# A change to a kernel

A Trainium2 kernel in raw Bass. Each change is traced through the code before it is run; then its result is given, and at the end why.

## The inputs

From the reference program:

~~~python
kernel_name = 'mk_adj_preln_d2_adj_r2_5f3689'
~~~

The reference program's inputs, by name, type and shape:

~~~text
x: float32 [4096, 128]
adj: float32 [4096, 4096]
L0_gnn_weight: float32 [128, 128]
L0_gnn_bias: float32 [128]
L1_gnn_context: float32 [4096, 256]
L1_gnn_W_common: float32 [128, 256]
L1_gnn_w_left: float32 [128]
L1_gnn_b_left: float32 []
L1_gnn_w_right: float32 [128]
L1_gnn_b_right: float32 []
~~~

## The kernel

This version passes the check below. Parts that the changes do not touch are left out, as marked.

~~~python
from contextlib import ExitStack
import concourse.bass as bass
from concourse import mybir
F32 = mybir.dt.float32
F16 = mybir.dt.float16
BF16 = mybir.dt.bfloat16
I8 = mybir.dt.int8
ALU = mybir.AluOpType
ACT = mybir.ActivationFunctionType
AX_X = mybir.AxisListType.X
RMAX = bass.bass_isa.ReduceOp.max
P = 128
Q = 32
NQ = P // Q
L = 4
CH = L * P
XSLOTS = 4
HB = 2
HALVES = L // HB
TSLOTS = 4
MIN_NORM2 = 1e-30
MAX_NORM = 1.0 - 1e-5
ARTANH_RIM = 6.103033822758835
ARTANH_CLIP = 1.0 - 1e-7
LN_EPS = 1e-5
SLOPE = 0.2
SCALE = 4096.0
class Steps:
    def __init__(self, eng, sem, base=0):
        self.eng, self.sem, self.base, self.n = eng, sem, base, 0
    def __call__(self, ins):
        self.n += 1
        ins.then_inc(self.sem, 1)
        self.eng.wait_ge(self.sem, self.base + self.n)
def bass_two_graph_layers(nc, x, adj, weight, bias, context, w_common, w_left, b_left, w_right, b_right, out):
    N, D = x.shape
    C = context.shape[1]
    NK = N // P
    NC = N // CH
    TH = NC * HALVES
    GW = 2 * D + 2
    assert D == P and NC % 2 == 0 and NC >= 4 and w_common.shape == (P, C)
    with ExitStack() as ctx:
        def sb(name, shape, dt):
            return ctx.enter_context(nc.sbuf_tensor(name, shape, dt))
        def sem(name):
            return ctx.enter_context(nc.semaphore(name))
        mask = sb("mask", [P, NC, NK, CH], I8)
        h2_room = sb("h2_room", [P, NK * D * 4], I8)
        room = sb("room", [P, NK * D * 4 + XSLOTS * CH * L * 4 + TSLOTS * CH * 4], I8)
# ... lines 51 to 55 left out
        r_col = sb("r_col", [P, NK], F32)
# ... lines 57 to 60 left out
        post = sb("post", [P, 64], F32)
        stats = sb("stats", [P, L, 6], F32)
        mv = sb("mv", [P, L, 2], F32)
        powers = sb("powers", [P, 2 * L], F32)
        def view(tensor, offset, shape, dt):
            size = {F32: 4, F16: 2, BF16: 2}[dt]
            n = 1
            for s in shape:
                n *= s
            v = tensor[:, offset:offset + n * size].bitcast(dt)
            if len(shape) == 2:
                v = v.rearrange("p (a b) -> p a b", a=shape[0])
            if len(shape) == 3:
                v = v.rearrange("p (a b c) -> p a b c", a=shape[0], b=shape[1])
            return v
        o = 0
        xt = view(room, o, [NK, D], F32)
        o += NK * D * 4
        loaded = view(room, o, [XSLOTS, L * NQ, L * Q], F32)
        o += XSLOTS * CH * L * 4
        turned = view(room, o, [TSLOTS, CH], F32)
        o = 0
        G = [None, None]
        for w in (0, 1):
            G[w] = view(room, o, [NK, GW], F16)
            o += NK * GW * 2
        pos = view(room, o, [2, L, CH], BF16)
        o += 2 * L * CH * 2
        neg = view(room, o, [2, L, CH], BF16)
        o += 2 * L * CH * 2
        edge = view(room, o, [2, HB, CH], BF16)
        o += 2 * HB * CH * 2
        nl_even = view(room, o, [CH], F32)
        h2 = view(h2_room, 0, [NK, D], F32)
        o = 0
        nl_odd = view(h2_room, o, [CH], F32)
        o += CH * 4
        summed = view(h2_room, o, [L, GW], F32)
        o += L * GW * 4
        neg_part = view(h2_room, o, [2, GW], F32)
        o += 2 * GW * 4
        y = view(h2_room, o, [L, D], F32)
        o += L * D * 4
        x1k = view(h2_room, o, [L, D], F32)
        nl = [nl_even, nl_odd]
        scratch = mask[:, :, :, :].rearrange("p c k i -> p (c k i)")
        place = [NK * CH]
        def tmp(shape):
            n = 4
            for d in shape:
                n *= d
            place[0] += n
            assert place[0] <= NC * NK * CH
            return view(scratch, place[0] - n, shape, F32)
        x_in, h, mx, cx = tmp([NK, D]), tmp([NK, D]), tmp([NK, D]), tmp([NK, C])
        W_in, WT, WTb, b_colv, hb_colv = tmp([D]), tmp([D]), tmp([1]), tmp([1]), tmp([1])
        bias_b, hb, b_sq = tmp([D]), tmp([D]), tmp([D])
# ... lines 118 to 122 left out
        ps = ctx.enter_context(nc.psum_tensor("ps", [P, 8, 512], F32))
# ... lines 124 to 127 left out
        ps_mb = ps[:, 4, 0:NK]
        ps_W, ps_v = ps[:, 5, 0:P + 1], ps[:, 5, P + 4:P + 8]
        ps_lr = ps[:, 5, 256:256 + 2 * NK]
        ps_cxT = [ps[:, 6, :], ps[:, 7, :]]
        ps_nl = ps[:, 4, 128:128 + P]
        nl_dram = nc.dram_tensor("neg_left", (NK, P), F32, kind="Internal").ap()
        weights_in, context_weights_in = sem("weights_in"), sem("context_weights_in")
        x_in_sem, cx_in = [sem(f"x_loaded_{l}") for l in range(L)], [sem(f"context_loaded_{l}") for l in range(L)]
        zeroed, ident_made, powers_made = sem("ident_zeroed"), sem("ident_made"), sem("powers_made")
        adj_in = [sem(f"adj_loaded_{s}") for s in range(XSLOTS)]
        block_turned, block_multiplied, half_signed = sem("block_turned"), sem("block_multiplied"), sem("half_signed")
        dve_step, split_step, pool_step = sem("dve_step"), sem("split_step"), sem("pool_step")
        bias_summed, bias_powers, bias_tanh, bias_ready = (sem("bias_summed"), sem("bias_powers"), sem("bias_tanh"),
                                                           sem("bias_ready"))
        small_turned, wt_copied, wtb_made = sem("small_turned"), sem("wt_copied"), sem("wtb_made")
        var0_ready, rstd0_ready, affine_ready, h_ready = (sem("var0_ready"), sem("rstd0_ready"), sem("affine_ready"),
                                                          sem("h_ready"))
        hT_turned, hT_copied, h_squared = sem("hT_turned"), sem("hT_copied"), sem("h_squared")
        mx_done, mx_squared, mx_copied = sem("mx_done"), sem("mx_squared"), sem("mx_copied")
        roots_asked, roots_done = sem("roots_asked"), sem("roots_done")
        act_asked, act_done = sem("act_asked"), sem("act_done")
# ... lines 149 to 156 left out
        relu_ready, u_squared, relu_squared = sem("relu_ready"), sem("u_squared"), sem("relu_squared")
        sums_ready, norms_ready = sem("sums_ready"), sem("norms_ready")
        shrunk_ready, tanh_ready = sem("shrunk_ready"), sem("tanh_ready")
        xk_loaded, x1_ready, x1_stored = sem("xk_loaded"), sem("x1_ready"), sem("x1_stored")
        var_ready, std_ready, norm2_ready, h2_ready = (sem("var_ready"), sem("std_ready"), sem("norm2_ready"),
                                                       sem("h2_ready"))
        nl_loaded = [sem("nl_loaded_even"), sem("nl_loaded_odd")]
        weight_cols = sem("weight_cols")
        head_ready, rest_ready, rest0_ready = sem("head_ready"), sem("rest_ready"), sem("rest0_ready")
        edge_ready, parts_ready, parts_used = sem("edge_ready"), sem("parts_ready"), sem("parts_used")
        rows_summed, neg_scaled, rows_taken = sem("rows_summed"), sem("neg_scaled"), sem("rows_taken")
        recip_ready, summed_read = sem("recip_ready"), sem("summed_read")
        y_relu, rest0_scaled = sem("y_relu"), sem("rest0_scaled")
        x1_loaded, y_ready, out_stored = sem("x1_loaded"), sem("y_ready"), sem("out_stored")
        def nodes(t):
            return t.rearrange("(s b l q) d -> s b q l d", b=NQ, l=L, q=Q)
        x_n, out_n = nodes(x), nodes(out)
        x_l, cx_l = (t.rearrange("(s b l q) d -> l b q s d", b=NQ, l=L, q=Q) for t in (x, context))
        adj_n = adj.rearrange("(s r p) (g b j) -> s g b p r j", r=CH // Q, p=Q, b=NQ, j=L * Q)
        def pick(view_, c):
            if isinstance(c, int):
                return view_[c]
            v = view_[bass.ds(c, 1)]
            names = "abdefg"[:len(v.shape) - 1]
            return v.rearrange(f"z {' '.join(names)} -> (z {names[0]}) {' '.join(names[1:])}")
        def chunked(eng, chunk):
            chunk(0, 0)
            chunk(1, 1)
            with eng.Fori(1, NC // 2) as pair:
                chunk(pair * 2, 0)
                chunk(pair * 2 + 1, 1)
        def cols(t, start, n):
            return t[:, start:start + n] if isinstance(start, int) else t[:, bass.ds(start, n)]
        def nl_count(c, parity):
            if isinstance(c, int):
                return 16 * (c // 2 + 1)
            return c * 8 + (8 if parity else 16)
        def by_l(t, l, j=None):
            v = t.rearrange("p (s l) d -> p l s d", l=L)[:, l]
            return v if j is None else v[:, j * L:(j + 1) * L]
        def cols_l(t, l, j=None):
            v = t.rearrange("p (s l) -> p l s", l=L)[:, l]
            return v if j is None else v[:, j * L:(j + 1) * L]
        groups = [(u // 2, u % 2, [L * s + u // 2 for s in range(L * (u % 2), L * (u % 2) + L)])
                  for u in range(NK // L)]
        NG = len(groups)
        assert NK // L // 2 == L
        block = ctx.enter_context(nc.Block())
        @block.sync
        def _(sp):
            for t, src, into in ((x_in, x_l, x_in_sem), (cx, cx_l, cx_in)):
                for l in range(L):
                    for b in range(NQ):
                        sp.dma_start(by_l(t, l)[b * Q:(b + 1) * Q], src[l, b]).then_inc(into[l], 16)
            def store_x1(p):
                sp.wait_ge(x1_ready, p + 1)
                os = pick(out_n, p)
                for b in range(NQ):
                    sp.dma_start(os[b], xk[b * Q:(b + 1) * Q]).then_inc(x1_stored, 16)
            def load_x(p):
                if not (isinstance(p, int) and p == 0):
                    sp.wait_ge(x1_stored, p * (16 * NQ))
                    sp.wait_ge(h2_ready, p)
                xs = pick(x_n, p)
                for b in range(NQ):
                    sp.dma_start(xk[b * Q:(b + 1) * Q], xs[b]).then_inc(xk_loaded, 16)
            def load(c, _):
                rows = pick(adj_n, c)
                for g in range(NC):
                    if not (isinstance(c, int) and c == 0 and g < XSLOTS):
                        sp.wait_ge(block_turned, c * NK + L * (g - XSLOTS + 1))
                    for b in range(NQ):
                        sp.dma_start(loaded[b * Q:(b + 1) * Q, g % XSLOTS], rows[g, b]).then_inc(
                            adj_in[g % XSLOTS], 16)
                    if g == 1 and not (isinstance(c, int) and c < 2):
                        store_x1(c - 2)
                    if g == 3 and not (isinstance(c, int) and c < 1):
                        load_x(c - 1)
            chunked(sp, load)
            store_x1(NC - 2)
            load_x(NC - 1)
            def neg_left_row(c, parity):
                sp.dma_start(nl[parity], (nl_dram[c * L:(c + 1) * L] if isinstance(c, int) else
                                          nl_dram[bass.ds(c * L, L)]).rearrange("(a l) p -> a (l p)", a=1)
                             .broadcast_to([P, CH])).then_inc(nl_loaded[parity], 16)
            def rows_out(p):
                os = pick(out_n, p)
                for b in range(NQ):
                    sp.dma_start(x1k[b * Q:(b + 1) * Q], os[b]).then_inc(x1_loaded, 16)
                sp.wait_ge(y_ready, p + 1)
                for b in range(NQ):
                    sp.dma_start(os[b], y[b * Q:(b + 1) * Q]).then_inc(out_stored, 16)
            def chunk_of_phase_2(c, parity):
                sp.wait_ge(parts_ready, c * TH - TH)
                neg_left_row(c, parity)
                rows_out(c - 2)
            sp.wait_ge(nl_stored, 16)
            sp.wait_ge(block_multiplied, NC * NK)
            sp.wait_ge(half_signed, NC * TH)
            neg_left_row(0, 0)
            store_x1(NC - 1)
            sp.wait_ge(x1_stored, NC * 16 * NQ)
            sp.wait_ge(rest_ready, NK)
            sp.wait_ge(rest0_ready, NC)
            neg_left_row(1, 1)
            with sp.Fori(1, NC // 2) as pair:
# ... lines 263 to 265 left out
            rows_out(NC - 1)
            sp.wait_ge(out_stored, NC * 16 * NQ)
        @block.gpsimd
        def _(pool):
# ... lines 270 to 282 left out
            def power(dst, src, exponent):
                n = src.shape[1]
                return nc.gpsimd.tensor_tensor(dst, src, exponent.broadcast_to([P, n]), ALU.pow)
            pool.wait_ge(bias_summed, 1)
            power(post[:, 1:2], post[:, 0:1], root)
            power(post[:, 3:4], post[:, 0:1], inv_root).then_inc(bias_powers, 1)
            for l in range(L):
                pool.wait_ge(var0_ready, l + 1)
# ... lines 291 to 301 left out
            pool.wait_ge(rmax_part, 1)
            nc.gpsimd.partition_all_reduce(post[:, 63:64], post[:, 62:63], P, RMAX).then_inc(rmax_all, 1)
            pool.wait_ge(nl_copied, 1)
            pool.dma_start(nl_dram, nlT[0:NK, :]).then_inc(nl_stored, 16)
            def norms(p):
                pool.wait_ge(sums_ready, p + 1)
                nc.gpsimd.tensor_tensor(post[:, 8:16], post[:, 0:8], powers[:], ALU.pow).then_inc(norms_ready, 1)
            def inverse_std(p):
                pool.wait_ge(var_ready, p + 1)
                nc.gpsimd.tensor_tensor(post[:, 48:52], post[:, 40:44], powers[:, 0:L], ALU.pow).then_inc(std_ready, 1)
            with pool.Fori(0, NC - 1) as p:
                norms(p)
# ... lines 314 to 318 left out
            for g in range(NC):
# ... lines 320 to 326 left out
                pool.wait_ge(head_ready, 2 * L * (g + 1))
                nc.gpsimd.tensor_tensor(G[0][:, ks, D:2 * D], scaled, G[0][:, ks, 0:D], ALU.subtract).then_inc(
                    rest0_ready, 1)
                if g == 0:
                    inverse_std(NC - 1)
            def last_steps(c, parity):
                step = Steps(pool, pool_step, c)
                pool.wait_ge(recip_ready, c + 1)
                if not (isinstance(c, int) and c == 0):
                    pool.wait_ge(out_stored, c * (16 * NQ))
                step(nc.gpsimd.tensor_tensor(y, summed[:, :, 0:D], summed[:, :, D:2 * D], ALU.add))
                ins = nc.gpsimd.tensor_tensor(y, y, post[:, 52:52 + L].unsqueeze(2).broadcast_to([P, L, D]), ALU.mult)
                ins.then_inc(summed_read, 1)
                pool.wait_ge(y_relu, c + 1)
                pool.wait_ge(x1_loaded, c * (16 * NQ) + 16 * NQ)
                nc.gpsimd.tensor_tensor(y, y, x1k, ALU.add).then_inc(y_ready, 1)
            chunked(pool, last_steps)
        @block.tensor
        def _(pe):
# ... lines 346 to 353 left out
            for hf in range(2):
                mm = pe.matmul(ps_v[:, 2 * hf:2 * hf + 2], Wc[:, hf * P:(hf + 1) * P], wlr[:, 0:2], start=True,
                               stop=True)
            mm.then_inc(v_made, 1)
            for u in range(NG + 1):
                if u < NG:
# ... lines 360 to 362 left out
                    for n, k in enumerate(groups[u][2]):
                        mm = pe.transpose(ps_hT[u % 2][:, n * P:(n + 1) * P], h[:, k, :], ident[:])
                    mm.then_inc(hT_turned, 1)
                if u >= 1:
                    t = u - 1
# ... lines 368 to 370 left out
                    for n, k in enumerate(groups[t][2]):
                        lhs = hT[:, t % 2, n * P:(n + 1) * P]
                        pe.matmul(ps_mx[t % 2][:, n, :], lhs, WT, start=True, stop=True)
                        mm = pe.matmul(ps_mb[:, k:k + 1], lhs, WTb, start=True, stop=True)
                    mm.then_inc(mx_done, 1)
            pe.wait_ge(v_copied, 1)
            for l in range(L):
                pe.wait_ge(cx_in[l], 16 * NQ)
            for u in range(NK // 2 + 1):
                if u < NK // 2:
                    if u >= 2:
                        pe.wait_ge(cx_copied, u - 1)
                    for n in range(4):
                        mm = pe.transpose(ps_cxT[u % 2][:, n * P:(n + 1) * P],
                                          cx[:, 2 * u + n // 2, (n % 2) * P:(n % 2 + 1) * P], ident[:])
                    mm.then_inc(cx_turned, 1)
                if u >= 1:
                    t = u - 1
                    pe.wait_ge(cx_copied, t + 1)
                    for n in range(4):
                        k = 2 * t + n // 2
                        mm = pe.matmul(ps_lr[:, 2 * k:2 * k + 2], cxT[:, t % 2, n * P:(n + 1) * P],
                                       vc[:, n % 2, :], start=(n % 2 == 0), stop=(n % 2 == 1))
            mm.then_inc(lr_made, 1)
            def turn_support(p):
                pe.wait_ge(support_copied, p + 1)
                if not (isinstance(p, int) and p == 0):
                    pe.wait_ge(relu_ready, p)
                    pe.wait_ge(u_squared, p)
                for l in range(L):
                    mm = pe.transpose(support[:, l, :], support_T[:, l * P:(l + 1) * P], ident[:])
                mm.then_inc(support_turned, 1)
            def product(c, parity):
                number = isinstance(c, int)
                if not number or c >= 2:
                    pe.wait_ge(support_copied, c - 1)
                for k in range(NK):
# ... lines 408 to 410 left out
                    pe.matmul(acc[parity], xt[:, k, :], turned[:, k % TSLOTS, :],
                              start=(k == 0), stop=(k == NK - 1)).then_inc(block_multiplied, 1)
                    if k == 4 and not (number and c == 0):
                        turn_support(c - 1)
                    if k == 8 and number and c == 0:
                        pe.wait_ge(nl_ready, 1)
                        pe.transpose(ps_nl[0:NK, :], sv[:, 23, :], ident[:]).then_inc(nl_turned, 1)
            chunked(pe, product)
            turn_support(NC - 1)
            def attend(c, parity):
                number = isinstance(c, int)
                for g in range(NC):
                    pe.wait_ge(parts_ready, c * TH + HALVES * (g + 1))
                    for t in range(L):
                        if g == 0 and not (number and c == 0):
                            pe.wait_ge(rows_taken, c * L + t - L + 1)
                        if g == 0 and number and c == 0:
                            if t == 0:
                                pe.wait_ge(weight_cols, 1)
                            if t == 2:
                                pe.wait_ge(sums_ready, NC)
                        for kk in range(L):
                            k = g * L + kk
                            if number and c == 0 and t == 0:
                                pe.wait_ge(head_ready, 2 * (k + 1))
                                pe.wait_ge(rest_ready, k + 1)
                                pe.wait_ge(rest0_ready, g + 1)
                            for w, part in ((0, neg), (1, pos)):
                                mm = pe.matmul(ps[:, 2 * t + w, 0:GW], part[:, g % 2, kk, t * P:(t + 1) * P],
                                               G[w][:, k, :], start=(k == 0), stop=(k == NK - 1))
                        if g == NC - 1:
                            mm.then_inc(rows_summed, 1)
                        elif t == L - 1:
                            mm.then_inc(parts_used, 1)
            chunked(pe, attend)
        @block.scalar
        def _(act):
            act.dma_start(W_in, weight).then_inc(weights_in, 16)
            act.dma_start(b_colv, bias.rearrange("(d a) -> d a", a=1)).then_inc(weights_in, 16)
            act.dma_start(bias_b, bias.rearrange("(a d) -> a d", a=1).broadcast_to([P, D])).then_inc(weights_in, 16)
            act.wait_ge(small_turned, 1)
            nc.scalar.activation(WT, ps_W[:, 0:P], ACT.Copy).then_inc(wt_copied, 1)
            act.wait_ge(bias_powers, 1)
            nc.scalar.activation(post[:, 2:3], post[:, 1:2], ACT.Tanh).then_inc(bias_tanh, 1)
            def copy_hT(u):
                act.wait_ge(hT_turned, u + 1)
                if u >= 2:
                    act.wait_ge(mx_done, u - 1)
                nc.scalar.activation(hT[:, u % 2, :], ps_hT[u % 2], ACT.Copy).then_inc(hT_copied, 1)
            def copy_mx(u):
                l, j, ks = groups[u]
                act.wait_ge(mx_done, u + 1)
                act.wait_ge(h_squared, u + 1)
                nc.scalar.activation(by_l(h, l, j), ps_mx[u % 2], ACT.Square).then_inc(mx_squared, 1)
                nc.scalar.activation(by_l(mx, l, j), ps_mx[u % 2], ACT.Copy).then_inc(mx_copied, 1)
            for u, (l, j, ks) in enumerate(groups):
                act.wait_ge(affine_ready, l + 1)
                for k in ks:
                    nc.scalar.activation(h[:, k, :], x_in[:, k, :], ACT.Relu, bias=sv[:, 3, k:k + 1],
                                         scale=sv[:, 2, k:k + 1]).then_inc(h_ready, 1)
                if u >= 1:
                    copy_hT(u - 1)
# ... lines 473 to 477 left out
            def copy_cx(u):
                act.wait_ge(cx_turned, u + 1)
                nc.scalar.activation(cxT[:, u % 2, :], ps_cxT[u % 2], ACT.Copy).then_inc(cx_copied, 1)
# ... lines 481 to 483 left out
            def some_cx(n):
                for _ in range(n):
                    copy_cx(todo.pop(0))
# ... lines 487 to 494 left out
            for k in range(NK):
                if k >= 2:
                    act.wait_ge(xt_ready, k - 1)
                nc.scalar.activation(fb[:, k % 2, :], hb, ACT.Copy, scale=sv[:, 14, k:k + 1]).then_inc(fb_ready, 1)
            def post_steps(p):
                row = p * L
                def copy():
                    act.wait_ge(block_multiplied, p * NK + NK)
                    if not (isinstance(p, int) and p == 0):
                        act.wait_ge(support_turned, p)
                    nc.scalar.activation(support_T[:], acc_of[0], ACT.Copy).then_inc(support_copied, 1)
                def squares():
                    act.wait_ge(relu_ready, p + 1)
                    nc.scalar.activation(sq1, support, ACT.Square).then_inc(u_squared, 1)
                    nc.scalar.activation(sq2, relu_u[:], ACT.Square).then_inc(relu_squared, 1)
                def tanh():
                    act.wait_ge(shrunk_ready, p + 1)
                    nc.scalar.activation(post[:, 28:32], post[:, 24:28], ACT.Tanh).then_inc(tanh_ready, 1)
                def normed():
                    act.wait_ge(norm2_ready, p + 1)
                    for l in range(L):
                        dst = (h2[:, row + l, :] if isinstance(p, int) else
                               h2[:, bass.ds(row + l, 1), :].rearrange("p o d -> p (o d)"))
                        ins = nc.scalar.activation(dst, xk[:, l, :], ACT.Relu, bias=post[:, 36 + l:37 + l],
                                                   scale=post[:, 48 + l:49 + l])
                    ins.then_inc(h2_ready, 1)
                return {0: copy, 4: squares, 8: tanh, 13: normed}
            acc_of = [None]
            def signs(c, parity):
                number = isinstance(c, int)
                acc_of[0] = acc[1 - parity]
# ... lines 526 to 529 left out
                for half in range(TH):
                    act.wait_ge(block_turned, c * NK + HB * (half + 1))
                    slots = half % HALVES * HB
                    nc.scalar.activation(mc[:, half * HB:(half + 1) * HB, :], turned[:, slots:slots + HB, :],
# ... lines 534 to 544 left out
            def edges(c, parity):
                number = isinstance(c, int)
                mc = mask[:, c] if number else mask[:, bass.ds(c, 1)].rearrange("p o k i -> p (o k) i")
                for g in range(NC):
                    if number and c == 0:
                        act.wait_ge(h2_ready, g + 1)
                        for k in range(g * L, g * L + L):
                            for w, s_col in ((0, s0_col), (1, s1_col)):
                                nc.scalar.activation(G[w][:, k, 0:D], h2[:, k, :], ACT.Copy,
                                                     scale=s_col[:, k:k + 1]).then_inc(head_ready, 1)
                    for hf in range(HALVES):
                        half = g * HALVES + hf
                        if not (number and c == 0 and half < 2):
                            act.wait_ge(parts_ready, c * TH + half - 1)
                        nc.scalar.activation(edge[:, half % 2], mc[:, half * HB:(half + 1) * HB, :],
                                             ACT.Relu).then_inc(edge_ready, 1)
                        if number and c == 0 and half in (1, 5):
                            last[8 if half == 1 else 13]()
                    if g == 0 and not (number and c == 0):
                        scale_rows(c - 1)
                    if g == NC // 2 and not (number and c == 0):
                        relu_rows(c - 1)
            def relu_rows(p):
                act.wait_ge(summed_read, p + 1)
                nc.scalar.activation(y, y, ACT.Relu).then_inc(y_relu, 1)
            def scale_rows(p):
                for t in range(L):
                    act.wait_ge(rows_summed, p * L + t + 1)
                    if not (isinstance(p, int) and p == 0 and t < 2):
                        act.wait_ge(rows_taken, p * L + t - 1)
                    nc.scalar.activation(neg_part[:, t % 2, :], ps[:, 2 * t, 0:GW], ACT.Copy,
                                         scale=cols(b_col, p * L + t, 1)).then_inc(neg_scaled, 1)
            chunked(act, edges)
            scale_rows(NC - 1)
            relu_rows(NC - 1)
        @block.vector
        def _(dve):
            v = nc.vector
            step = Steps(dve, dve_step)
            def affine0(l):
                dve.wait_ge(rstd0_ready, l + 1)
                v.scalar_tensor_tensor(out=cols_l(sv[:, 3, :], l), in0=by_l(mv0, l)[:, :, 0], scalar=-1.0,
                                       in1=cols_l(sv[:, 2, :], l), op0=ALU.mult, op1=ALU.mult).then_inc(
                    affine_ready, 1)
            for l in range(L):
# ... lines 590 to 598 left out
                step(ins)
                v.tensor_scalar(cols_l(sv[:, 0, :], l), by_l(mv0, l)[:, :, 1], LN_EPS, None, ALU.add).then_inc(
                    var0_ready, 1)
                if l == 0:
                    dve.wait_ge(weights_in, 16 * 3)
                    step(v.tensor_tensor(b_sq, bias_b, bias_b, ALU.mult))
                    step(v.reduce_sum(post[:, 0:1], b_sq, AX_X))
                    v.tensor_scalar(post[:, 0:1], post[:, 0:1], MIN_NORM2, None, ALU.max).then_inc(bias_summed, 1)
            affine0(L - 1)
            dve.wait_ge(bias_tanh, 1)
            step(v.scalar_tensor_tensor(out=post[:, 4:5], in0=post[:, 2:3], scalar=MAX_NORM, in1=post[:, 3:4],
                                        op0=ALU.min, op1=ALU.mult))
            v.tensor_scalar(hb_colv, b_colv, post[:, 4:5], None, ALU.mult).then_inc(bias_ready, 1)
            step(v.tensor_scalar(hb, bias_b, post[:, 4:5], None, ALU.mult))
            step(v.tensor_tensor(b_sq, hb, hb, ALU.mult))
# ... lines 614 to 630 left out
            def artanh_over(n, inv, dst, cap, asked):
# ... lines 632 to 634 left out
                v.tensor_scalar(lo, p, 1.0, None, ALU.add)
                v.tensor_scalar(hi, p, -1.0, 1.0, ALU.mult, ALU.add).then_inc(act_asked, 1)
                step(v.tensor_tensor(q, p, p, ALU.mult))
                step(v.tensor_scalar(s, q, 1.0 / 13, None, ALU.mult))
# ... lines 639 to 656 left out
            XY = sv[:, 16, :]
            step(v.tensor_tensor(XY, P1, MB, ALU.mult))
            step(v.tensor_scalar(XY, XY, 2.0, 1.0, ALU.mult, ALU.add))
            A, B, DEN = sv[:, 17, :], sv[:, 18, :], sv[:, 19, :]
# ... lines 661 to 681 left out
            for k in range(NK):
# ... lines 683 to 685 left out
                v.scalar_tensor_tensor(out=xt[:, k, :], in0=mx[:, k, :], scalar=T1[:, k:k + 1], in1=fb[:, k % 2, :],
                                       op0=ALU.mult, op1=ALU.add).then_inc(xt_ready, 1)
            E1, E0, EA, EB = (sv[:, n, :] for n in (16, 17, 18, 19))
            R = post[:, 63:64]
            def left_right():
                lr = ps_lr.rearrange("p (k w) -> p w k", w=2)
                dve.wait_ge(lr_made, 1)
                dve.wait_ge(context_weights_in, 16 * 5)
                v.tensor_scalar(r_col[:], lr[:, 1], wlr[:, 3:4], None, ALU.add)
                step(v.tensor_scalar(l_col[:], lr[:, 0], wlr[:, 2:3], None, ALU.add))
                v.tensor_scalar(sv[:, 23, :], l_col[:], -1.0, None, ALU.mult).then_inc(nl_ready, 1)
                v.reduce_max(post[:, 62:63], r_col[:], AX_X).then_inc(rmax_part, 1)
            def exponents():
                dve.wait_ge(nl_turned, 1)
                v.tensor_copy(nlT[0:NK, :], ps_nl[0:NK, :]).then_inc(nl_copied, 1)
                dve.wait_ge(rmax_all, 1)
                v.tensor_scalar(EA, l_col[:], R, None, ALU.add)
                step(v.tensor_scalar(E1, r_col[:], R, None, ALU.subtract))
                v.tensor_scalar(E0, E1, SLOPE, None, ALU.mult)
                step(v.tensor_scalar(EB, EA, SLOPE, None, ALU.mult))
                step(v.tensor_tensor(sv[:, 13, :], EA, EB, ALU.max))
                v.tensor_tensor(EA, EA, sv[:, 13, :], ALU.subtract)
                v.tensor_tensor(EB, EB, sv[:, 13, :], ALU.subtract).then_inc(expo_asked, 1)
            def weights():
                dve.wait_ge(expo_done, 1)
                v.tensor_copy(a_col[:], EA)
                v.tensor_copy(b_col[:], EB)
                v.tensor_scalar(s1_col[:], E1, SCALE, None, ALU.mult)
                step(v.tensor_scalar(s0_col[:], E0, SCALE, None, ALU.mult))
            at_chunk_0 = {4: left_right, 12: exponents, 24: weights}
            POST = 6
            def post_steps(p):
                first = isinstance(p, int) and p == 0
                chain = Steps(dve, dve_step, p * POST + step.n)
                UI, RN, INV, F, VN, TH_, TF, CO = (post[:, a:b] for a, b in (
                    (8, 12), (12, 16), (16, 20), (20, 24), (24, 28), (28, 32), (32, 36), (56, 60)))
                def relu():
                    dve.wait_ge(support_turned, p + 1)
                    v.tensor_scalar(relu_u[:], support, 0.0, None, ALU.max).then_inc(relu_ready, 1)
                def sums():
                    dve.wait_ge(u_squared, p + 1)
                    v.reduce_sum(post[:, 0:4], sq1, AX_X)
                    dve.wait_ge(relu_squared, p + 1)
                    chain(v.reduce_sum(post[:, 4:8], sq2, AX_X))
                    v.tensor_scalar(post[:, 0:8], post[:, 0:8], MIN_NORM2, None, ALU.max).then_inc(sums_ready, 1)
                def shrink():
                    dve.wait_ge(norms_ready, p + 1)
                    chain(v.tensor_scalar(F, UI, ARTANH_RIM, 1.0, ALU.mult, ALU.min))
                    v.tensor_tensor(VN, F, RN, ALU.mult).then_inc(shrunk_ready, 1)
                def residual():
                    dve.wait_ge(tanh_ready, p + 1)
                    v.reciprocal(INV, VN)
                    chain(v.scalar_tensor_tensor(out=TF, in0=TH_, scalar=MAX_NORM, in1=F, op0=ALU.min, op1=ALU.mult))
                    chain(v.tensor_tensor(CO, TF, INV, ALU.mult))
                    dve.wait_ge(xk_loaded, p * (16 * NQ) + 16 * NQ)
                    for l in range(L):
                        ins = v.scalar_tensor_tensor(out=xk[:, l, :], in0=relu_u[:, l, :], scalar=CO[:, l:l + 1],
                                                     in1=xk[:, l, :], op0=ALU.mult, op1=ALU.add)
                    ins.then_inc(x1_ready, 1)
                def spread():
                    dve.wait_ge(x1_ready, p + 1)
                    for l in range(L):
                        ins = v.bn_stats(stats[:, l, :], xk[:, l, :])
                    chain(ins)
                    v.memset(post[:, 61:62], 0.0)
                    for l in range(L):
                        ins = v.bn_aggr(mv[:, l, :], stats[:, l, :])
                    chain(ins)
                    v.tensor_scalar(post[:, 40:44], mv[:, :, 1], LN_EPS, None, ALU.add).then_inc(var_ready, 1)
                def affine():
                    dve.wait_ge(std_ready, p + 1)
                    if not first:
                        dve.wait_ge(h2_ready, p)
                    v.scalar_tensor_tensor(out=post[:, 36:40], in0=mv[:, :, 0], scalar=-1.0, in1=post[:, 48:52],
                                           op0=ALU.mult, op1=ALU.mult).then_inc(norm2_ready, 1)
                    chain_len[0] = chain.n
                return {6: relu, 10: sums, 14: shrink, 18: residual, 21: spread, 25: affine}
            chain_len = [0]
            def turn(c, parity):
                number = isinstance(c, int)
                steps = at_chunk_0 if number and c == 0 else post_steps(c - 1)
                for k in range(NK):
# ... lines 768 to 770 left out
                    if not (number and c == 0 and k < TSLOTS):
                        dve.wait_ge(block_multiplied, c * NK + k - TSLOTS + 1)
                        if k % HB == 0:
                            dve.wait_ge(half_signed, c * TH + (k - TSLOTS) // HB + 1)
                    v.transpose(
                        turned[:, k % TSLOTS, :].rearrange("p (l b i) -> p b l i", l=L, b=NQ),
                        loaded[:, g % XSLOTS, :, l * Q:(l + 1) * Q].rearrange("p (b l) q -> p b l q", b=NQ)).then_inc(
                        block_turned, 1)
                    if k in steps:
                        steps[k]()
            chunked(dve, turn)
            last = [f for _, f in sorted(post_steps(NC - 1).items())]
            last.pop(0)()
            last.pop(0)()
            dve.wait_ge(block_multiplied, NC * NK)
            for w, s_col in ((0, s0_col), (1, s1_col)):
                ins = v.tensor_copy(G[w][:, :, 2 * D], s_col[:])
            Steps(dve, split_step)(ins)
            for w, s_col in ((0, s0_col), (1, s1_col)):
                ins = v.tensor_tensor(G[w][:, :, 2 * D + 1], s_col[:], G[w][:, :, 2 * D], ALU.subtract)
            ins.then_inc(weight_cols, 1)
            SPLIT = TH + 1
            def split(c, parity):
                number = isinstance(c, int)
                chain = Steps(dve, split_step, c * SPLIT + 1)
                dve.wait_ge(nl_loaded[parity], nl_count(c, parity))
                for g in range(NC):
                    if number and c == 0:
                        for k in range(g * L, g * L + L):
                            dve.wait_ge(head_ready, 2 * (k + 1))
                            v.scalar_tensor_tensor(out=G[1][:, k, D:2 * D], in0=h2[:, k, :],
                                                   scalar=s1_col[:, k:k + 1], in1=G[1][:, k, 0:D],
                                                   op0=ALU.mult, op1=ALU.subtract).then_inc(rest_ready, 1)
                    for hf in range(HALVES):
                        half = g * HALVES + hf
                        dve.wait_ge(edge_ready, c * TH + half + 1)
                        if hf == 0 and g == 1 and not (number and c == 0):
                            dve.wait_ge(rows_summed, c * L)
                        elif hf == 0 and g != 1 and not (number and c == 0 and g == 0):
                            dve.wait_ge(parts_used, c * (NC - 1) + (g - 1 if g else 0))
                        for kk in range(HB):
                            k = half * HB + kk
                            ins = v.scalar_tensor_tensor(out=pos[:, g % 2, hf * HB + kk, :], in0=nl[parity],
                                                         scalar=r_col[:, k:k + 1], in1=edge[:, half % 2, kk, :],
                                                         op0=ALU.is_le, op1=ALU.mult)
                        chain(ins)
                        v.tensor_tensor(neg[:, g % 2, hf * HB:(hf + 1) * HB, :], edge[:, half % 2],
                                        pos[:, g % 2, hf * HB:(hf + 1) * HB, :], ALU.subtract).then_inc(parts_ready, 1)
                        if number and c == 0 and half in (0, 1, 2, 4):
                            last.pop(0)()
                    if g == 0 and not (number and c == 0):
                        take_rows(c - 1, chain)
                if number and c == 0:
                    chain(v.memset(post[:, 60:61], 0.0))
            def take_rows(p, chain):
                if not (isinstance(p, int) and p == 0):
                    dve.wait_ge(summed_read, p)
                for t in range(L):
                    dve.wait_ge(neg_scaled, p * L + t + 1)
                    v.scalar_tensor_tensor(out=summed[:, t, :], in0=ps[:, 2 * t + 1, 0:GW],
                                           scalar=cols(a_col, p * L + t, 1), in1=neg_part[:, t % 2, :],
                                           op0=ALU.mult, op1=ALU.add).then_inc(rows_taken, 1)
                dve.wait_ge(rows_taken, p * L + L)
                chain(v.tensor_tensor(post[:, 56:60], summed[:, :, 2 * D], summed[:, :, 2 * D + 1], ALU.add))
                v.reciprocal(post[:, 52:56], post[:, 56:60]).then_inc(recip_ready, 1)
            chunked(dve, split)
            take_rows(NC - 1, Steps(dve, split_step, NC * SPLIT + 1))
_INS = ['x', 'adj', 'L0_gnn_weight', 'L0_gnn_bias', 'L1_gnn_context', 'L1_gnn_W_common', 'L1_gnn_w_left',
        'L1_gnn_b_left', 'L1_gnn_w_right', 'L1_gnn_b_right']
_OUTS = [((4096, 128), 'float32')]
def kernel(**inputs):
    import numpy as _np
    import concourse.bacc as _bacc
    from concourse import mybir as _mybir
    from concourse.bass_utils import run_bass_kernel_spmd as _run
    nc = _bacc.Bacc("TRN2", target_bir_lowering=False, num_devices=1)
    arrays, args = {}, []
    for name in _INS:
# ... lines 849 to 852 left out
        args.append(nc.dram_tensor(f"in_{name}_dram", a.shape, _mybir.dt.from_np(a.dtype), kind="ExternalInput").ap())
    for i, (shape, dtype) in enumerate(_OUTS):
        dt = _mybir.dt.from_np(_np.dtype(dtype))
        args.append(nc.dram_tensor(f"out_{i}_dram", shape, dt, kind="ExternalOutput").ap())
# ... lines 857 to 860 left out
~~~

## The check

Each version is built for the chip and then run in the instruction-level simulator with its race detector on. The run must end, and the outputs must be finite and agree with the reference within bounds. A version can fail by a data race, a semaphore race, a deadlock, NaN or inf, wrong values, a read of memory that it has not written, or a refusal by the build. The simulator fills memory that was never written with NaN and refuses most reads of bytes that still belong to an earlier tile. The race detector takes semaphore waits and drains, with what follows from them, as order. Queue order serves between TensorE's matmuls and transposes, except in the row-tile case below; on another engine it does not order a compute instruction's write after an earlier compute instruction's read, whatever the distance. It also counts as data races, when nothing orders them, two engines on one PSUM bank and 32-partition quadrant, reads included; two matmuls from different row tiles of one tiling mode into one bank and quadrant; and two Pool instructions in which different Q7 cores both read or both write the same 16 partitions, the cores being counted from each operand's start partition. A wait on an engine's compute instruction covers its earlier compute instructions. Most reads of SBUF or PSUM bytes last written under another tensor's name are refused, padding included.

## Change 1, to the kernel above

~~~diff
--- before.py
+++ after.py
@@ -84,13 +84,13 @@
         for w in (0, 1):
             G[w] = view(room, o, [NK, GW], F16)
             o += NK * GW * 2
-        pos = view(room, o, [2, L, CH], BF16)
-        o += 2 * L * CH * 2
-        neg = view(room, o, [2, L, CH], BF16)
-        o += 2 * L * CH * 2
-        edge = view(room, o, [2, HB, CH], BF16)
-        o += 2 * HB * CH * 2
+        pos, neg = [], []
+        for slots in (pos, neg):
+            for _ in range(2):
+                slots.append(view(room, o, [L, CH], BF16))
+                o += L * CH * 2
         nl_even = view(room, o, [CH], F32)
+        assert o + CH * 4 <= room.shape[1]
         h2 = view(h2_room, 0, [NK, D], F32)
         o = 0
         nl_odd = view(h2_room, o, [CH], F32)
@@ -105,6 +105,8 @@
         nl = [nl_even, nl_odd]
         scratch = mask[:, :, :, :].rearrange("p c k i -> p (c k i)")
         place = [NK * CH]
+        for n, slots in enumerate((pos, neg, pos, neg)):
+            slots.append(view(scratch, n * L * CH * 2, [L, CH], BF16))
         def tmp(shape):
             n = 4
             for d in shape:
@@ -136,7 +138,8 @@
         zeroed, ident_made, powers_made = sem("ident_zeroed"), sem("ident_made"), sem("powers_made")
         adj_in = [sem(f"adj_loaded_{s}") for s in range(XSLOTS)]
         block_turned, block_multiplied, half_signed = sem("block_turned"), sem("block_multiplied"), sem("half_signed")
-        dve_step, split_step, pool_step = sem("dve_step"), sem("split_step"), sem("pool_step")
+        dve_step, pool_step, weight_heads, weights_summed = (sem("dve_step"), sem("pool_step"), sem("weight_heads"),
+                                                            sem("weights_summed"))
         bias_summed, bias_powers, bias_tanh, bias_ready = (sem("bias_summed"), sem("bias_powers"), sem("bias_tanh"),
                                                            sem("bias_ready"))
         small_turned, wt_copied, wtb_made = sem("small_turned"), sem("wt_copied"), sem("wtb_made")
@@ -163,7 +166,9 @@
         nl_loaded = [sem("nl_loaded_even"), sem("nl_loaded_odd")]
         weight_cols = sem("weight_cols")
         head_ready, rest_ready, rest0_ready = sem("head_ready"), sem("rest_ready"), sem("rest0_ready")
-        edge_ready, parts_ready, parts_used = sem("edge_ready"), sem("parts_ready"), sem("parts_used")
+        edges_ready, signs_ready, compared, coded = (sem("edges_ready"), sem("signs_ready"), sem("compared"),
+                                                     sem("coded"))
+        parts_ready, parts_used = sem("parts_ready"), sem("parts_used")
         rows_summed, neg_scaled, rows_taken = sem("rows_summed"), sem("neg_scaled"), sem("rows_taken")
         recip_ready, summed_read = sem("recip_ready"), sem("summed_read")
         y_relu, rest0_scaled = sem("y_relu"), sem("rest0_scaled")
@@ -191,6 +196,8 @@
             if isinstance(c, int):
                 return 16 * (c // 2 + 1)
             return c * 8 + (8 if parity else 16)
+        def slot(c, g):
+            return g % 2 if isinstance(c, int) and c == 0 else (g + 2) % 4
         def by_l(t, l, j=None):
             v = t.rearrange("p (s l) d -> p l s d", l=L)[:, l]
             return v if j is None else v[:, j * L:(j + 1) * L]
@@ -247,7 +254,7 @@
                 for b in range(NQ):
                     sp.dma_start(os[b], y[b * Q:(b + 1) * Q]).then_inc(out_stored, 16)
             def chunk_of_phase_2(c, parity):
-                sp.wait_ge(parts_ready, c * TH - TH)
+                sp.wait_ge(parts_ready, c * NC - NC)
                 neg_left_row(c, parity)
                 rows_out(c - 2)
             sp.wait_ge(nl_stored, 16)
@@ -420,7 +427,7 @@
             def attend(c, parity):
                 number = isinstance(c, int)
                 for g in range(NC):
-                    pe.wait_ge(parts_ready, c * TH + HALVES * (g + 1))
+                    pe.wait_ge(parts_ready, c * NC + g + 1)
                     for t in range(L):
                         if g == 0 and not (number and c == 0):
                             pe.wait_ge(rows_taken, c * L + t - L + 1)
@@ -436,7 +443,7 @@
                                 pe.wait_ge(rest_ready, k + 1)
                                 pe.wait_ge(rest0_ready, g + 1)
                             for w, part in ((0, neg), (1, pos)):
-                                mm = pe.matmul(ps[:, 2 * t + w, 0:GW], part[:, g % 2, kk, t * P:(t + 1) * P],
+                                mm = pe.matmul(ps[:, 2 * t + w, 0:GW], part[slot(c, g)][:, kk, t * P:(t + 1) * P],
                                                G[w][:, k, :], start=(k == 0), stop=(k == NK - 1))
                         if g == NC - 1:
                             mm.then_inc(rows_summed, 1)
@@ -552,14 +559,27 @@
                             for w, s_col in ((0, s0_col), (1, s1_col)):
                                 nc.scalar.activation(G[w][:, k, 0:D], h2[:, k, :], ACT.Copy,
                                                      scale=s_col[:, k:k + 1]).then_inc(head_ready, 1)
-                    for hf in range(HALVES):
-                        half = g * HALVES + hf
-                        if not (number and c == 0 and half < 2):
-                            act.wait_ge(parts_ready, c * TH + half - 1)
-                        nc.scalar.activation(edge[:, half % 2], mc[:, half * HB:(half + 1) * HB, :],
-                                             ACT.Relu).then_inc(edge_ready, 1)
-                        if number and c == 0 and half in (1, 5):
-                            last[8 if half == 1 else 13]()
+                    if number and c == 0:
+                        if g >= 2:
+                            act.wait_ge(parts_used, g - 1)
+                    elif number and c == 1 and g < 2:
+                        act.wait_ge(edges_ready, NC)
+                    elif g == 3:
+                        act.wait_ge(rows_summed, c * L)
+                    else:
+                        act.wait_ge(parts_used, c * (NC - 1) + g - 3 if g > 3 else
+                                    c * (NC - 1) - (NC - 1) + g + 5)
+                    nc.scalar.activation(neg[slot(c, g)], mc[:, g * L:(g + 1) * L, :], ACT.Relu,
+                                         scale=4.0).then_inc(edges_ready, 1)
+                    if g == 0:
+                        act.wait_ge(nl_loaded[parity], nl_count(c, parity))
+                    for kk in range(HB, L):
+                        k = g * L + kk
+                        ins = nc.scalar.activation(pos[slot(c, g)][:, kk, :], nl[parity], ACT.Sign, scale=-1.0,
+                                                   bias=r_col[:, k:k + 1])
+                    ins.then_inc(signs_ready, 1)
+                    if number and c == 0 and g in (0, 2):
+                        last[8 if g == 0 else 13]()
                     if g == 0 and not (number and c == 0):
                         scale_rows(c - 1)
                     if g == NC // 2 and not (number and c == 0):
@@ -785,44 +805,46 @@
             dve.wait_ge(block_multiplied, NC * NK)
             for w, s_col in ((0, s0_col), (1, s1_col)):
                 ins = v.tensor_copy(G[w][:, :, 2 * D], s_col[:])
-            Steps(dve, split_step)(ins)
+            ins.then_inc(weight_heads, 1)
+            dve.wait_ge(weight_heads, 1)
             for w, s_col in ((0, s0_col), (1, s1_col)):
                 ins = v.tensor_tensor(G[w][:, :, 2 * D + 1], s_col[:], G[w][:, :, 2 * D], ALU.subtract)
             ins.then_inc(weight_cols, 1)
-            SPLIT = TH + 1
+            def compare(c, parity, g):
+                dve.wait_ge(edges_ready, c * NC + g + 1)
+                for kk in range(HB):
+                    k = g * L + kk
+                    ins = v.tensor_scalar(pos[slot(c, g)][:, kk, :], nl[parity], r_col[:, k:k + 1], -1.0,
+                                          ALU.is_le, ALU.add)
+                ins.then_inc(compared, 1)
             def split(c, parity):
                 number = isinstance(c, int)
-                chain = Steps(dve, split_step, c * SPLIT + 1)
                 dve.wait_ge(nl_loaded[parity], nl_count(c, parity))
+                ahead = not (number and c == 0)
+                if ahead:
+                    compare(c, parity, 0)
                 for g in range(NC):
-                    if number and c == 0:
+                    pos_g, neg_g = pos[slot(c, g)], neg[slot(c, g)]
+                    if not ahead:
+                        compare(c, parity, g)
                         for k in range(g * L, g * L + L):
                             dve.wait_ge(head_ready, 2 * (k + 1))
                             v.scalar_tensor_tensor(out=G[1][:, k, D:2 * D], in0=h2[:, k, :],
                                                    scalar=s1_col[:, k:k + 1], in1=G[1][:, k, 0:D],
                                                    op0=ALU.mult, op1=ALU.subtract).then_inc(rest_ready, 1)
-                    for hf in range(HALVES):
-                        half = g * HALVES + hf
-                        dve.wait_ge(edge_ready, c * TH + half + 1)
-                        if hf == 0 and g == 1 and not (number and c == 0):
-                            dve.wait_ge(rows_summed, c * L)
-                        elif hf == 0 and g != 1 and not (number and c == 0 and g == 0):
-                            dve.wait_ge(parts_used, c * (NC - 1) + (g - 1 if g else 0))
-                        for kk in range(HB):
-                            k = half * HB + kk
-                            ins = v.scalar_tensor_tensor(out=pos[:, g % 2, hf * HB + kk, :], in0=nl[parity],
-                                                         scalar=r_col[:, k:k + 1], in1=edge[:, half % 2, kk, :],
-                                                         op0=ALU.is_le, op1=ALU.mult)
-                        chain(ins)
-                        v.tensor_tensor(neg[:, g % 2, hf * HB:(hf + 1) * HB, :], edge[:, half % 2],
-                                        pos[:, g % 2, hf * HB:(hf + 1) * HB, :], ALU.subtract).then_inc(parts_ready, 1)
-                        if number and c == 0 and half in (0, 1, 2, 4):
-                            last.pop(0)()
-                    if g == 0 and not (number and c == 0):
-                        take_rows(c - 1, chain)
-                if number and c == 0:
-                    chain(v.memset(post[:, 60:61], 0.0))
-            def take_rows(p, chain):
+                    dve.wait_ge(signs_ready, c * NC + g + 1)
+                    dve.wait_ge(compared, c * NC + g + 1)
+                    v.tensor_tensor(pos_g, pos_g, neg_g, ALU.add).then_inc(coded, 1)
+                    if ahead and g + 1 < NC:
+                        compare(c, parity, g + 1)
+                    dve.wait_ge(coded, c * NC + g + 1)
+                    v.tensor_scalar(neg_g, pos_g, 3.0, None, ALU.is_equal)
+                    v.tensor_scalar(pos_g, pos_g, 4.0, None, ALU.is_ge).then_inc(parts_ready, 1)
+                    if not ahead and g < 4:
+                        last.pop(0)()
+                    if g == 0 and ahead:
+                        take_rows(c - 1)
+            def take_rows(p):
                 if not (isinstance(p, int) and p == 0):
                     dve.wait_ge(summed_read, p)
                 for t in range(L):
@@ -831,10 +853,12 @@
                                            scalar=cols(a_col, p * L + t, 1), in1=neg_part[:, t % 2, :],
                                            op0=ALU.mult, op1=ALU.add).then_inc(rows_taken, 1)
                 dve.wait_ge(rows_taken, p * L + L)
-                chain(v.tensor_tensor(post[:, 56:60], summed[:, :, 2 * D], summed[:, :, 2 * D + 1], ALU.add))
+                v.tensor_tensor(post[:, 56:60], summed[:, :, 2 * D], summed[:, :, 2 * D + 1], ALU.add).then_inc(
+                    weights_summed, 1)
+                dve.wait_ge(weights_summed, p + 1)
                 v.reciprocal(post[:, 52:56], post[:, 56:60]).then_inc(recip_ready, 1)
             chunked(dve, split)
-            take_rows(NC - 1, Steps(dve, split_step, NC * SPLIT + 1))
+            take_rows(NC - 1)
 _INS = ['x', 'adj', 'L0_gnn_weight', 'L0_gnn_bias', 'L1_gnn_context', 'L1_gnn_W_common', 'L1_gnn_w_left',
         'L1_gnn_b_left', 'L1_gnn_w_right', 'L1_gnn_b_right']
 _OUTS = [((4096, 128), 'float32')]
~~~

### Trace

1. The hunks, in order.
 - `pos`, `neg` become lists of `[L, CH]` BF16 slots in `room`. `edge` goes and `nl_even` moves.
 - Slots 2 and 3 of each lie in `scratch` (the `mask` tensor), bytes 0 to 16383.
 - `split_step` goes; `weight_heads` and `weights_summed` come.
 - `edge_ready` gives way to `edges_ready`, `signs_ready`, `compared` and `coded`; `parts_ready` now counts per g.
 - `slot(c, g)` is new.
 - SP and PE waits are rescaled to NC per chunk.
 - ACT `edges` works per g: Relu with scale 4 into `neg`, Sign into `pos`, with `last[8]` after g=0 and `last[13]` after g=2.
 - DVE `split` uses `compare`, an add and two tests; `last.pop(0)()` runs for g < 4; `take_rows` loses `chain`.

2. Space. With NK=32, NC=8, D=128, CH=512 and GW=258, `room` holds 16384+32768+8192 = 57344 bytes. The two G take 33024, the four slots 4096 each up to 49408, and `nl_even` ends at 51456, so the new assert holds. The mask slots end at 4·4096 = 16384 = `NK * CH`, exactly mask chunk 0.

3. Does a slot in mask chunk 0 get overwritten while still needed? Slots 2 and 3 are first used at c=1, g=0 and 1. There ACT executes `act.wait_ge(edges_ready, NC)`, and value 8 means all eight Relu reads of chunk 0 have completed. `compare` on DVE waits for `edges_ready` 9, later still. This closes, and the tensor name remains `mask`.

4. Reuse of slots, by number.
 - c=0, g=2 waits `parts_used` 1 (g=0, same slot 0); g=7 waits 6 (g=5).
 - c=1, g=2 uses slot 0, last used at c=0, g=6, and waits 7-7+2+5 = 7, which is that group.
 - c=1, g=3 waits `rows_summed` 4, the end of chunk 0.
 - g=4 waits c·7+1, which is g=0 of the same chunk.
 - c=2, g=0 uses slot 2, last used by c=1, g=4, the 12th increment; it waits 14-7+5 = 12.
 All agree. PE had waited on `parts_ready`, so DVE's accesses are covered too.

5. First writes in `room`. Are the old contents still being read? `pos[0]` to `neg[1]` cover 33024 to 49408, which is `loaded` slots 2 and 3 plus 256 bytes of `turned` slot 0. ACT's own `act.wait_ge(block_turned, c * NK + HB * (half + 1))` reaches 256 in chunk 7. The printed `copy` waits `block_multiplied` 256 for p=7, and `squares` waits on `relu_ready`, which descends from `support_copied`, itself after ACT's last signs. `copy` and `squares` for p=7 are called in omitted lines, but `sums` for p=7 needs `u_squared`. `nl_even` is loaded behind `block_multiplied` 256 and `half_signed` 128. No fault shows here.

6. `nl` is now read by ACT as well. The reload for chunk c waits `parts_ready` (c-1)·8, so chunk c-2 is finished, and DVE had waited `signs_ready` for each of its groups. This closes.

7. The arithmetic. For kk < 2, is_le plus -1 gives 0 or -1; for kk ≥ 2, Sign gives -1, 0 or 1. `neg` holds 0 or 4 if the mask signs are ±1 or 0. The sum is 3 for an edge on the negative side and at least 4 for one on the positive side; without an edge it is at most 1. Equality counts as positive, as is_le did. In-place DVE steps are separated by the `compared` and `coded` waits, and the two tests only share a read of `pos_g`, except that the second also writes it elementwise. The first test reads `pos_g` before that write without a wait between them, which raises a possible write-after-read race.

8. Is that write ordered after the read? `v.tensor_scalar(neg_g, pos_g, 3.0, None, ALU.is_equal)` is followed at once by `v.tensor_scalar(pos_g, pos_g, 4.0, None, ALU.is_ge)`. Both are DVE instructions on the same start quadrant, and the only earlier wait is on `coded`, before both. The check's rule says queue order on DVE does not order a write after an earlier read. This is a race candidate in every group, starting at c=0, g=0.

9. Moved post steps. Can ACT and DVE still meet in chunk 0? DVE's `last` begins with six functions: relu, sums, shrink, residual, spread, affine. Two are popped before `chunked`. The remaining four now run after g=0, 1, 2 and 3, so `affine`, which makes the eighth `norm2_ready`, runs after g=3. ACT calls `last[13]`, `normed`, at the end of g=2, and it waits `norm2_ready` at p+1 = 8. By then `edges_ready` is 3. DVE at g=3 begins with `compare(c, parity, 3)`, whose first line waits `edges_ready` 4. That increment is ACT's g=3 Relu, behind `normed`.

10. Does any other route release it? `edges_ready` has one producer, ACT's Relu. `norm2_ready` has one, `affine`. Pool delivers `std_ready` 8 from `var_ready` after g=2, but `affine` itself is not reached. Formerly `affine` came after half 4 and `normed` after half 5, and half 4 needed only `edge_ready` 5, already issued. The grouping turned half 5 into g=2 but half 4 into g=3. The cycle is certain on every schedule, provided ACT's `last` is `post_steps(NC - 1)`, whose binding is omitted but whose keys 8 and 13 match.

11. The remaining places. `weight_heads` orders the copy before the subtraction. `weights_summed` at p+1 replaces the chain before the reciprocal. PE's `c * NC + g + 1` matches one `parts_ready` per g.

12. Weighing. The pair in step 8 is reached first in time, at g=0. Yet it is two streaming instructions on one in-order engine; the Trainium skill's VectorE page says the next op does not start until the pipe empties, but warns that this is no visibility fence and that an unheld op starts earlier. So it stays a serious competitor as a data race. The step 9 cycle stops the run on every schedule. The forecast is a deadlock in chunk 0 between ACT after g=2 and DVE at g=3, with the race as the alternative.

Verdict before the run: it deadlocks (chance of passing: 2 in 100).

### Result

The version deadlocked.

~~~text
DeadlockException: Deadlock detected!
simulate(): machine quiescent with 24 timeline(s) still parked — deadlock:
  core 0 I-1826: parked on SemWait { wait: SyncWait { sync_type: semaphore, id: 187, ant_name: Some("parts_ready"), wait_mode: sem_ge_imm, wait_value: Some(4), wait_reg: None }, receive_overhead_ns: 12 }
  core 0 I-3555: parked on SemWait { wait: SyncWait { sync_type: semaphore, id: 175, ant_name: Some("norm2_ready"), wait_mode: sem_ge_imm, wait_value: Some(8), wait_reg: None }, receive_overhead_ns: 8 }
  core 0 I-5075: parked on SemWait { wait: SyncWait { sync_type: semaphore, id: 183, ant_name: Some("edges_ready"), wait_mode: sem_ge_imm, wait_value: Some(4), wait_reg: None }, receive_overhead_ns: 7 }
[cut]
~~~

## Trying a fix

Step 9: the cut message parks I-3555 on `norm2_ready` 8 (ACT, `normed`), I-5075 on `edges_ready` 4 (DVE, `compare`) and I-1826 on `parts_ready` 4 (PE). `last[13]` must follow ACT's g=3. The same slip recurs at c=1: `scale_rows` precedes g=1's Relu. Step 8's write gets a wait.

~~~diff
--- before.py
+++ after.py
@@ -579,7 +579,7 @@
                                                    bias=r_col[:, k:k + 1])
                     ins.then_inc(signs_ready, 1)
-                    if number and c == 0 and g in (0, 2):
+                    if number and c == 0 and g in (0, 3):
                         last[8 if g == 0 else 13]()
-                    if g == 0 and not (number and c == 0):
+                    if g == 1 and not (number and c == 0):
                         scale_rows(c - 1)
                     if g == NC // 2 and not (number and c == 0):
@@ -838,6 +838,7 @@
                     if ahead and g + 1 < NC:
                         compare(c, parity, g + 1)
-                    dve.wait_ge(coded, c * NC + g + 1)
-                    v.tensor_scalar(neg_g, pos_g, 3.0, None, ALU.is_equal)
+                    dve.wait_ge(coded, c * (2 * NC) + 2 * g + 1)
+                    v.tensor_scalar(neg_g, pos_g, 3.0, None, ALU.is_equal).then_inc(coded, 1)
+                    dve.wait_ge(coded, c * (2 * NC) + 2 * g + 2)
                     v.tensor_scalar(pos_g, pos_g, 4.0, None, ALU.is_ge).then_inc(parts_ready, 1)
                     if not ahead and g < 4:
~~~

ACT issues g=3's Relu and Sign before `normed`, so `affine` is reached. From c=1, `compare(c, parity, 1)` gets its Relu before ACT's `scale_rows` waits at t=2 for `rows_taken`, which DVE raises only after that compare. `coded` now rises twice per group, to 128, and orders the in-place test after the first one's read. Pool's `inverse_std` needs only DVE's g=2. The remaining risk is a race or an omitted line. Chance of passing: 83 in 100.

The patched version passed the check.

The pass confirms that the patched program ends with both cycles open; it was not run on a chip. "must follow ACT's g=3" is too strong: DVE could pop `affine` before g=3's `compare`. "needs only DVE's g=2" omits `head_ready` 8. The check's stated rule for DVE asks for an order there, which the added `coded` wait gives. Row scaling now waits behind g=1's Relu and Signs.

## Why change 1 failed

Each engine passes its waits in queue order, and in the printed code each awaited increment of the two cycles has one producer. Before the change, `affine` followed half 4 and `normed` followed half 5, so DVE never needed an edge that ACT held back. DVE also ran `take_rows` before its first wait for an edge of g=1.

The second cycle lay in chunk 1, which the failing run never reached. `compare(c, parity, 1)` waits for `edges_ready` 10 and stood before `take_rows(0)`. ACT's `scale_rows(0)` stood before that Relu, and at t=2 it waits for `rows_taken` 1, which `take_rows(0)` alone raises. Work may be moved ahead of an exchange only if the other queue issues what it waits for without that exchange.

A chip would hang too; the Trainium skill's debugging page names unsatisfiable semaphore waits as a cause of hangs.

The trace in hindsight. The forecast was right, and by the real cause: the deciding steps 9 and 10 hold, and the message prints the two waits that they name. Step 10 rests on the left-out binding of ACT's `last`; the `norm2_ready` wait in the message supports it. Its remark that half 4 needed only `edge_ready` 5 leaves out `parts_used` 1. Step 5 is off in one detail: 33024 lies 256 bytes inside `loaded` slot 2, whose first 256 bytes fall under `G[1]` instead.

The trace missed the second cycle, in chunk 1: step 11 lists remaining places without following `scale_rows(c - 1)` against `take_rows(c - 1)`. The race candidate of steps 7 and 8 did not show in the failing run: DVE, parked on `edges_ready` 4, had run both tests in g=0, 1 and 2, and the failing version's message, printed only in part, names the deadlock and no race; the patched version has a `coded` wait between the `is_equal` and `is_ge` lines.

To carry over. When a change regroups loops that carry interleaved waits on two engines, list for each new position which increment it waits for, and check that the other engine can issue it without needing anything later in the waiting queue, in the first chunk and again in the next, including work moved ahead of an older exchange.
